# Per-group gather semaphores and a thinned set of cross-engine waits in the windowed GNN edge loop

A Trainium2 kernel in raw Bass, reviewed for correctness before it was run.

## The reference

~~~python
import numpy as np
import jax
import jax.numpy as jnp
def _softmax(x, axis=-1):
    return jax.nn.softmax(x, axis=axis)
def _gelu(x):
    return jax.nn.gelu(x, approximate=True)
def _silu(x):
    return jax.nn.silu(x)
def _sigmoid(x):
    return jax.nn.sigmoid(x)
def _layernorm(x, axis=-1, eps=1e-05):
    m = jnp.mean(x, axis=axis, keepdims=True)
    v = jnp.var(x, axis=axis, keepdims=True)
    return (x - m) / jnp.sqrt(v + eps)
def _scatter_add(tgt, idx, src, axis=0):
    return tgt.at[idx].add(src)
def _segment_sum(src, seg, n):
    return jax.ops.segment_sum(src, seg, n)
kernel_name = 'mk_gnn_resnorm_d1_gnn_r8_f50dca'
def setup_inputs(seed: int=0):
    np.random.seed(seed)
    _w = jnp.asarray
    def _rec_inputs():
        import jax
        import jax.numpy as jnp
        _gk = jax.random.key(seed)
        x = -0.0001006 + 1 * jax.random.normal(jax.random.fold_in(_gk, 1), (6250, 96), jnp.float32)
        src = jax.random.randint(jax.random.fold_in(_gk, 2), (100000,), 0, 6250, jnp.int32)
        dst = jnp.minimum((6250 * jax.random.uniform(jax.random.fold_in(_gk, 3), (100000,)) ** 2.0).astype(jnp.int32), 49999)
        _o = jnp.argsort(dst, stable=True)
        src = src[_o]
        dst = dst[_o]
        edge_attr_96 = 5.93493e-05 + 1.00006 * jax.random.normal(jax.random.fold_in(_gk, 11), (100000, 96), jnp.float32)
        return (x, src, dst, edge_attr_96)
    x, src, dst, edge_attr_96 = _rec_inputs()
    def _L0_gnn_setup():
        import jax, jax.numpy as jnp
        import numpy as np
        N_NODES = 6250
        N_EDGES = 100000
        IN_DIM = 96
        NUM_HEADS = 8
        HEAD_DIM = IN_DIM // NUM_HEADS
        key = jax.random.key(seed)
        ks = jax.random.split(key, 11)
        s = 1.0 / np.sqrt(IN_DIM)
        return {'x': jax.random.normal(ks[0], (N_NODES, IN_DIM), dtype=jnp.float32), 'edge_index': jax.random.randint(ks[1], (2, N_EDGES), 0, N_NODES, dtype=jnp.int64), 'edge_attr': jax.random.normal(ks[2], (N_EDGES, IN_DIM), dtype=jnp.float32), 'Wq': jax.random.normal(ks[3], (IN_DIM, IN_DIM), dtype=jnp.float32) * s, 'bq': jax.random.normal(ks[4], (IN_DIM,), dtype=jnp.float32) * s, 'Wk': jax.random.normal(ks[5], (IN_DIM, IN_DIM), dtype=jnp.float32) * s, 'bk': jax.random.normal(ks[6], (IN_DIM,), dtype=jnp.float32) * s, 'We': jax.random.normal(ks[7], (IN_DIM, IN_DIM), dtype=jnp.float32) * s, 'be': jax.random.normal(ks[8], (IN_DIM,), dtype=jnp.float32) * s, 'Wv': jax.random.normal(ks[9], (IN_DIM, IN_DIM), dtype=jnp.float32) * s, 'bv': jax.random.normal(ks[10], (IN_DIM,), dtype=jnp.float32) * s}
    _L0_gnn_all = _L0_gnn_setup()
    _L0_gnn_in = {k: v for k, v in _L0_gnn_all.items() if k in ('Wq', 'bq', 'Wk', 'bk', 'We', 'be', 'Wv', 'bv')}
    del _L0_gnn_all
    return {'x': x, 'src': src, 'dst': dst, 'edge_attr_96': edge_attr_96, 'L0_gnn_Wq': _L0_gnn_in['Wq'], 'L0_gnn_bq': _L0_gnn_in['bq'], 'L0_gnn_Wk': _L0_gnn_in['Wk'], 'L0_gnn_bk': _L0_gnn_in['bk'], 'L0_gnn_We': _L0_gnn_in['We'], 'L0_gnn_be': _L0_gnn_in['be'], 'L0_gnn_Wv': _L0_gnn_in['Wv'], 'L0_gnn_bv': _L0_gnn_in['bv']}
def reference(x, src, dst, edge_attr_96, L0_gnn_Wq, L0_gnn_bq, L0_gnn_Wk, L0_gnn_bk, L0_gnn_We, L0_gnn_be, L0_gnn_Wv, L0_gnn_bv):
    import jax
    import jax.numpy as jnp
    def _L0_gnn_ref(x, edge_index, edge_attr, Wq, bq, Wk, bk, We, be, Wv, bv):
        import jax, jax.numpy as jnp
        import numpy as np
        N_NODES = 6250
        N_EDGES = 100000
        IN_DIM = 96
        NUM_HEADS = 8
        HEAD_DIM = IN_DIM // NUM_HEADS
        N = x.shape[0]
        H, D = (NUM_HEADS, HEAD_DIM)
        Q_h = (x @ Wq + bq).reshape(N, H, D)
        K_h = (x @ Wk + bk).reshape(N, H, D)
        V_h = (x @ Wv + bv).reshape(N, H, D)
        E = (edge_attr @ We + be).reshape(-1, H, D)
        src_idx = edge_index[0]
        dst_idx = edge_index[1]
        src = K_h[src_idx]
        dest = Q_h[dst_idx]
        score = src * dest / jnp.sqrt(jnp.asarray(D, x.dtype))
        score = score * E
        score = jnp.exp(jnp.clip(score.sum(-1, keepdims=True), -5.0, 5.0))
        msg = V_h[src_idx] * score
        wV = jax.ops.segment_sum(msg, dst_idx, num_segments=N)
        Z = jax.ops.segment_sum(score, dst_idx, num_segments=N)
        h_out = wV / (Z + 1e-06)
        return h_out.reshape(N, H * D)
    edge_index = jnp.stack([src, dst])
    x = _layernorm(x + _L0_gnn_ref(x, edge_index, edge_attr_96, L0_gnn_Wq, L0_gnn_bq, L0_gnn_Wk, L0_gnn_bk, L0_gnn_We, L0_gnn_be, L0_gnn_Wv, L0_gnn_bv), axis=-1)
    return x
_drawn_inputs = setup_inputs
def setup_inputs(seed=0):
    import zlib
    import numpy as np
    out = dict(_drawn_inputs(seed))
    spreads = {}
    factors = {}
    for name, (base, spread) in spreads.items():
        noise = np.random.default_rng([zlib.crc32(name.encode()), seed]).standard_normal(out[name].shape)
        drawn = base * np.exp(spread * noise) if base else spread * noise
        out[name] = jnp.asarray(drawn.astype(out[name].dtype))
    for name, factor in factors.items():
        out[name] = (out[name] * factor).astype(out[name].dtype)
    return out
~~~

## The kernel before

This version passed the check below.

Parts that the change does not touch are left out, as marked.

~~~python
import math
from contextlib import ExitStack
import numpy as np
import concourse.bass as bass
from concourse import mybir
F32 = mybir.dt.float32
BF16 = mybir.dt.bfloat16
I32 = mybir.dt.int32
U32 = mybir.dt.uint32
ALU = mybir.AluOpType
ACT = mybir.ActivationFunctionType
AX_X = mybir.AxisListType.X
P = 128
N_NODES, N_EDGES = 6250, 100000
HEADS, HEAD_DIM = 8, 12
DIM = HEADS * HEAD_DIM
SUMS = DIM + HEADS
EPS_Z, EPS_NORM, CLIP = 1e-6, 1e-5, 5.0
GROUP_TILES = 4
GROUP = GROUP_TILES * P
GROUPS = -(-N_EDGES // GROUP)
TILES = -(-N_EDGES // P)
EDGES_PADDED = GROUPS * GROUP
PAIRS = GROUPS // 2
QUAD = 4
QUADS = GROUPS // QUAD
WINDOW = 80
EARLY = 9
IN_FLIGHT = 8
NODE_TILES = -(-N_NODES // P)
TABLE_TILES = NODE_TILES + 1
TABLE_ROWS = TABLE_TILES * P
STAGE = 10
STAGES = TABLE_TILES // STAGE
RING_TILES, UNITS_IN_RING = 20, 4
UNIT_FIRST = [*(t + u for t in range(0, TABLE_TILES, 10) for u in (0, 6)), TABLE_TILES]
UNITS = len(UNIT_FIRST) - 1
KVQ = 3 * DIM
SPAN = 512
SPANS = -(-(N_NODES + 1) // SPAN)
ACC_NODES = SPANS * SPAN
FINAL_TILES = 4
STEP_NODES = FINAL_TILES * P
LAST_TILES = 3
FIRST_TILES = [*range(0, NODE_TILES - LAST_TILES, FINAL_TILES), NODE_TILES - LAST_TILES, NODE_TILES]
STEPS = len(FIRST_TILES) - 1
FINAL_RING = 3
KV_RING, EA_RING, REL_RING, QWIN_RING, PICK_RING, MSG_RING = 16, 8, 8, 8, 4, 4
QE_RING = 3
EARLY_UNPACED = 13
PRODUCTS_AHEAD, PACED_BY_PRODUCTS = 4, 13 * GROUP_TILES
LEAD_FIRST, LEAD_LEAST, LEAD_FALLS_EVERY = 13, 4, 8
GENERAL, WINDOWED, STREAMED = 0, 1, 2
PICK_ROUNDS, COLS_ACT, COLS_DVE, LOADED = 4, 16, 16, 16
ON_ACT = PICK_ROUNDS * COLS_ACT
LOCAL_T = GROUP_TILES - 1
PICK_FIRST, LOCAL_SETTLE, LOCAL_LEAD, STAGED = 2, 3, 3, 8
LOCALS = (GROUPS - 2 - PICK_FIRST - PICK_ROUNDS - LOCAL_SETTLE - LOCAL_LEAD) // PICK_ROUNDS + 1
PRODUCTS_AT = [PICK_FIRST + (i + 1) * PICK_ROUNDS + LOCAL_SETTLE for i in range(LOCALS)]
LOCAL = [at + LOCAL_LEAD for at in PRODUCTS_AT]
NODES = "sources are node numbers below N_NODES"
IN_RANGE = "the least of node numbers below N_NODES, and of N_NODES where edges are padded"
FINISHED_AFTER = [math.ceil(N_EDGES / GROUP * math.sqrt(first * P / N_NODES) + 0.4) for first in FIRST_TILES[1:STEPS]]
TURNED, WEIGHED, SUMMED, ADDED = 2, 3, 5, 5
LAG_TRANSPOSE, LAG_DIVIDE, LAG_RSTD, LAG_SHIFT, LAG_NORMALISE = 7, 7, 8, 9, 10
STREAMED_STEPS = sum(after + LAG_NORMALISE < GROUPS + ADDED for after in FINISHED_AFTER)
def tiles_of(group):
    return min(GROUP_TILES, TILES - group * GROUP_TILES)
def gathered_before(group):
    return GROUP_TILES * group - sum(g < group for g in LOCAL)
def gathered_tiles(group):
    return tiles_of(group) - (group in LOCAL)
def pick_round(group):
    local, round_ = divmod(group - PICK_FIRST, PICK_ROUNDS)
    return (local, round_) if 0 <= local < LOCALS else (None, None)
def picked_by_act(round_):
    return range(round_ * COLS_ACT, (round_ + 1) * COLS_ACT)
def picked_by_dve(round_):
    return range(ON_ACT + round_ * COLS_DVE, min(P, ON_ACT + (round_ + 1) * COLS_DVE))
def product_at(group):
    return [(i, group - at) for i, at in enumerate(PRODUCTS_AT) if 0 <= group - at < 2]
def lead(group):
    return max(LEAD_LEAST, LEAD_FIRST - max(0, group - KV_RING) // LEAD_FALLS_EVERY)
def edges_in(tile):
    return min(P, N_EDGES - tile * P)
def steps_at(group, lag, streamed):
    return [s for s in range(STREAMED_STEPS) if FINISHED_AFTER[s] + lag == group] if streamed else []
def node_bank(step, streamed):
    return (FINISHED_AFTER[step] if streamed and step < STREAMED_STEPS else step) % 2
def in_drain(step, streamed):
    return streamed and step >= STREAMED_STEPS - 1
def steps_left(streamed):
    return range(STREAMED_STEPS if streamed else 0, STEPS)
def tiles_in(step):
    return FIRST_TILES[step + 1] - FIRST_TILES[step]
# ... lines 96 to 99 left out
def stores_before(step):
    return sum(len(stores_of(s)) for s in range(step % FINAL_RING, step, FINAL_RING))
def build(nc, xT, x_rows, src_cols, src_local, dst_cols, dst_rows, eaT, weights, biases, ones, out):
    assert GROUPS % QUAD == 0 and TABLE_TILES % STAGE == 0 and STAGE % 2 == 0
    assert all(UNIT_FIRST[u + UNITS_IN_RING] == UNIT_FIRST[u] + RING_TILES for u in range(UNITS - UNITS_IN_RING))
    assert all(first % 2 == 0 for first in UNIT_FIRST)
    assert N_NODES + WINDOW <= ACC_NODES and N_NODES + P <= TABLE_ROWS + 1
    assert all(FIRST_TILES[step] == min(step * FINAL_TILES, NODE_TILES - LAST_TILES)
               for step in range(STREAMED_STEPS + 1))
    assert PICK_ROUNDS * (COLS_ACT + COLS_DVE) >= P > PICK_ROUNDS * (COLS_ACT + COLS_DVE) - PICK_ROUNDS
    assert max(COLS_ACT, COLS_DVE) <= LOADED and STAGED * P == 2 * GROUP
    assert LOCAL_SETTLE >= TURNED + 1 and LOCAL_LEAD >= 2 and PICK_ROUNDS >= 2 and LOCAL_LEAD + ADDED < KV_RING
    assert EARLY <= min(LOCAL) and max(LOCAL) < GROUPS - 1
    assert STAGED * PICK_ROUNDS > 2 * PICK_ROUNDS + LOCAL_SETTLE + 2 * TURNED
    assert EA_RING == REL_RING == QWIN_RING and WINDOW <= P
    assert PICK_RING > ADDED - WEIGHED and MSG_RING >= ADDED - TURNED and QE_RING > TURNED
    assert FINISHED_AFTER[STREAMED_STEPS - 2] + LAG_DIVIDE < GROUPS + 1 == FINISHED_AFTER[STREAMED_STEPS - 1] + LAG_DIVIDE
# ... lines 117 to 120 left out
    kv_table = nc.dram_tensor("kv_table", [TABLE_ROWS, 2 * DIM], F32).ap()
    q_table = nc.dram_tensor("q_table", [TABLE_ROWS, DIM], F32).ap()
    rel_rows_dram = nc.dram_tensor("rel_rows_dram", [GROUPS, GROUP], BF16).ap()
    base_dram = nc.dram_tensor("base_dram", [GROUPS], F32).ap()
    span_dram = nc.dram_tensor("span_dram", [GROUPS], F32).ap()
    with ExitStack() as ctx:
        def sb(name, shape, dt):
            return ctx.enter_context(nc.sbuf_tensor(name, shape, dt))
        def two_banks(name):
            return ctx.enter_context(nc.psum_tensor(name, [P, 2, 512], F32))
        def sem(name):
            return ctx.enter_context(nc.semaphore(name))
# ... lines 133 to 182 left out
        qe_t = sb("qe_t", [DIM, QE_RING, GROUP], F32)
        clipped = sb("clipped", [P, 2, GROUP_TILES, HEADS], F32)
        acc_t = sb("acc_t", [SUMS, ACC_NODES], F32)
        rows_f = acc_t[0:PAIRS, 0:2 * GROUP].rearrange("p (j e) -> p j e", j=2)
# ... lines 187 to 189 left out
        g_q = sb("g_q", [P, GROUP_TILES, DIM], F32)
        g_pick = kv[:, EARLY:].rearrange("p s t d -> p (s t d)")[:, 0:GROUP_TILES * SPAN].rearrange(
            "p (t n) -> p t n", t=GROUP_TILES)
        z_inv = sb("z_inv", [P, FINAL_RING, FINAL_TILES, HEADS], F32)
# ... lines 194 to 204 left out
        score = ps_dve[:, 2 * P:2 * P + 2 * GROUP_TILES * HEADS].rearrange(
            "p (b t h) -> p b t h", b=2, t=GROUP_TILES)
        weight = ps_dve[:, 3 * P:3 * P + GROUP_TILES * HEADS].rearrange("p (t h) -> p t h", t=GROUP_TILES)
        l_x = [sem(f"l_x{i}") for i in range(STAGES)]
        l_w = sem("l_w")
# ... lines 210 to 231 left out
        t_copy = sem("t_copy")
        d_table = [sem(f"d_table{i}") for i in range(UNITS_IN_RING)]
        x_tr = sem("x_tr")
        x_copy = sem("x_copy")
        x_mm = sem("x_mm")
        x_kv = sem("x_kv")
        r_chain = sem("r_chain")
        r_store = sem("r_store")
        r_rel = sem("r_rel")
        r_load = sem("r_load")
        r_cols = sem("r_cols")
        r_ready = sem("r_ready")
        e_kv = [sem(f"e_kv{i}") for i in range(IN_FLIGHT)]
        e_ea = [sem(f"e_ea{i}") for i in range(EA_RING)]
        e_rel = [sem(f"e_rel{i}") for i in range(REL_RING)]
        e_qwin = [sem(f"e_qwin{i}") for i in range(QWIN_RING)]
        e_dist = sem("e_dist")
        e_pt = sem("e_pt")
        e_e = sem("e_e")
        e_q = sem("e_q")
        e_kq = sem("e_kq")
        e_copy = sem("e_copy")
        e_qe = sem("e_qe")
        e_turn = sem("e_turn")
        e_sum = sem("e_sum")
        e_clip = sem("e_clip")
        e_weight = sem("e_weight")
        e_exp = sem("e_exp")
        e_msg = sem("e_msg")
        e_seg = sem("e_seg")
        e_acc = sem("e_acc")
        g_free = sem("g_free")
        g_idx = sem("g_idx")
        g_step = sem("g_step")
        g_gather = sem("g_gather")
        g_ea = sem("g_ea")
        g_e = sem("g_e")
        g_clip = sem("g_clip")
        g_exp = sem("g_exp")
# ... lines 271 to 274 left out
        f_tr = sem("f_tr")
        f_z = sem("f_z")
        f_div = sem("f_div")
        f_hx = sem("f_hx")
        f_stats = sem("f_stats")
        f_moments = sem("f_moments")
        f_log = sem("f_log")
        f_rstd = sem("f_rstd")
        f_shift = sem("f_shift")
        f_y = sem("f_y")
        f_y_last = sem("f_y_last")
        f_out = [sem(f"f_out{i}") for i in range(FINAL_RING)]
        def landing_of(group, t):
            return e_kv[(gathered_before(group) + t) % IN_FLIGHT]
        def landed(gathered):
            return e_kv[gathered % IN_FLIGHT], 16 * (gathered // IN_FLIGHT + 1)
        def node_sums(step, streamed):
            bank = ps_eq[step - (STREAMED_STEPS - 1)] if in_drain(step, streamed) else ps_seg[node_bank(step, streamed)]
            return bank[:, WINDOW:WINDOW + FINAL_TILES * SUMS]
        def local_of(group):
            return ps_qe[group % 2][:, GROUP_TILES * DIM:][:, 0:DIM]
        early_cols = EARLY * GROUP_TILES
        kv_store = kv_table.rearrange("(t p) d -> p t d", p=P)
        q_store = q_table.rearrange("(t p) d -> p t d", p=P)
        def path_of(eng):
            eng.wait_ge(r_ready, 1)
            return eng.value_load(path_i[0:1, 0:1], min_val=GENERAL, max_val=STREAMED)
        def bases_of(engine, quad):
# ... lines 303 to 327 left out
        def _(sp):
# ... lines 329 to 341 left out
            for u in range(UNITS):
                first, end = UNIT_FIRST[u:u + 2]
                slot = first % RING_TILES
                staged = node_stage[:, slot:slot + end - first, :]
                sp.wait_ge(t_copy, end // 2)
                sp.dma_start(kv_store[:, first:end, :], staged[:, :, 0:2 * DIM]).then_inc(d_table[u % UNITS_IN_RING], 16)
# ... lines 348 to 354 left out
            def load_features(group):
                slot = group % EA_RING
                sp.dma_start(ea[0:DIM, slot, :], eaT[:, group * GROUP:(group + 1) * GROUP]).then_inc(e_ea[slot], 16)
            def load_rows(group):
                slot = group % REL_RING
                sp.dma_start(rel_bc[:, slot, :], rel_groups[group:group + 1, :].to_broadcast([WINDOW, GROUP])
                             ).then_inc(e_rel[slot], 16)
            def load_window(group, base):
                sp.dma_start(q_win[0:WINDOW, group % QWIN_RING, :], q_table[bass.ds(base, WINDOW), :]
# ... lines 364 to 369 left out
            def store_result(step):
# ... lines 371 to 375 left out
                for tile, n, rows in stores_of(step):
                    first = (FIRST_TILES[step] + tile) * P
                    sp.dma_start(out[first:first + (n - 1) * P + rows, :].rearrange("(t p) d -> p t d", p=rows),
                                 y[0:rows, slot, tile:tile + n, :]).then_inc(f_out[slot], 16)
            def load_x(step):
                slot, first, n = step % FINAL_RING, FIRST_TILES[step], tiles_in(step)
                if step >= FINAL_RING:
                    sp.wait_ge(f_out[slot], 16 * stores_before(step))
                sp.dma_start(y[:, slot, 0:n, :], x_rows.rearrange("(t p) d -> p t d", p=P)[:, first:first + n, :]
                             ).then_inc(l_xn[slot], 16)
            def all_stored():
                for slot in range(FINAL_RING):
                    sp.wait_ge(f_out[slot], 16 * sum(len(stores_of(s)) for s in range(slot, STEPS, FINAL_RING)))
            def windowed(streamed):
                all_tables_stored(sp)
                stored, loaded = 0, 0
                sp.wait_ge(c_zero, 3)
                for quad in range(QUADS):
                    for group, base in enumerate(bases_of(mybir.EngineType.SP, quad), quad * QUAD):
                        if group >= EA_RING:
                            sp.wait_ge(e_dist, group - REL_RING + 1)
                            load_rows(group)
                            sp.wait_ge(e_q, group - EA_RING + 1)
                            load_features(group)
                        load_window(group, base)
                    while quad >= 2 and loaded < min(stored + FINAL_RING, STEPS):
                        load_x(loaded)
                        loaded += 1
                    while (streamed and stored < STREAMED_STEPS
                           and FINISHED_AFTER[stored] + LAG_NORMALISE < QUAD * (quad - 2)):
                        store_result(stored)
                        stored += 1
# ... lines 408 to 412 left out
            def general():
                all_tables_stored(sp)
                for step in range(FINAL_RING):
                    load_x(step)
                for slot in range(EA_RING):
                    sp.wait_ge(e_ea[slot], 16)
                    sp.wait_ge(e_rel[slot], 16)
                with sp.Fori(0, GROUPS) as group:
                    sp.wait_ge(g_free, group + 1)
# ... lines 422 to 435 left out
        def _(pool):
            nc.gpsimd.memset(ident[:], 0.0).then_inc(c_id0, 1)
            pool.wait_ge(c_id0, 1)
            nc.gpsimd.affine_select(out=ident[:], in_=ident[:], compare_op=ALU.not_equal, fill=1.0, base=0,
                                    pattern=[[-1, P]], channel_multiplier=1).then_inc(c_ident, 1)
            nc.gpsimd.iota(iota_i[:], pattern=[[1, SPAN]], base=0, channel_multiplier=0).then_inc(c_iota, 1)
            nc.gpsimd.iota(part_i[:], pattern=[[1, 1]], base=0, channel_multiplier=1).then_inc(c_iota, 1)
            def gather(rows, table, group, t, semaphore):
                tile = group * GROUP_TILES + t
                n = edges_in(tile)
                pool.indirect_dma_start(rows[0:n, :], None, table,
                                        bass.IndirectOffsetOnAxis(ap=src_idx[0:n, tile:tile + 1], axis=0)
                                        ).then_inc(semaphore, 16)
            def room_for(gathered):
                if gathered >= IN_FLIGHT:
                    pool.wait_ge(*landed(gathered - IN_FLIGHT))
            def gather_early(groups):
                for group in groups:
                    for t in range(GROUP_TILES):
                        made = min((group * GROUP_TILES + t) * 5 // 4 - EARLY_UNPACED, TABLE_TILES // 2)
                        if made > 0:
                            pool.wait_ge(t_mm, made)
                        room_for(group * GROUP_TILES + t)
                        gather(kv[:, group, t, 0:DIM], x_rows, group, t, landing_of(group, t))
            def keep_pace(group, t):
                round_ = group - lead(group)
                if group * GROUP_TILES + t < PACED_BY_PRODUCTS:
                    pool.wait_ge(x_mm, min(2 * EARLY, PRODUCTS_AHEAD + (group - EARLY) * GROUP_TILES + t))
                if t == 1 and round_ >= ADDED:
                    pool.wait_ge(e_acc, round_ - ADDED + 1)
                if t == 2 and round_ + 1 >= 0:
                    pool.wait_ge(e_qe, round_ + 2)
                if t == 3 and round_ + 1 >= TURNED:
                    pool.wait_ge(e_kq, round_ + 1 - TURNED + 1)
            pool.wait_ge(l_src_early, 16)
            gather_early(range(EARLY - 1))
            path = path_of(pool)
            gather_early(range(EARLY - 1, EARLY))
            pool.wait_ge(l_src, 16)
            def windowed(streamed):
                all_tables_stored(pool)
                for group in range(EARLY, GROUPS):
                    slot = group % KV_RING
                    if group >= KV_RING:
                        pool.wait_ge(e_msg, group - KV_RING + 1)
                    for t in range(gathered_tiles(group)):
                        keep_pace(group, t)
                        room_for(gathered_before(group) + t)
                        gather(kv[:, slot, t, :], kv_table, group, t, landing_of(group, t))
            def general():
                all_tables_stored(pool)
                pool.wait_ge(l_dst, 16)
                pool.wait_ge(x_kv, 2 * EARLY)
                with pool.Fori(0, GROUPS) as group:
                    pool.wait_ge(g_free, group + 1)
                    cols = bass.ds(group * GROUP_TILES, GROUP_TILES)
                    nc.gpsimd.tensor_copy(g_src[:], src_idx[:, cols]).then_inc(g_idx, 1)
                    nc.gpsimd.tensor_copy(g_dst[:], dst_idx[:, cols]).then_inc(g_idx, 1)
                    pool.wait_ge(g_idx, group * 2 + 2)
                    pool.sem_inc(g_step, 1)
                    for t in range(GROUP_TILES):
                        pool.indirect_dma_start(
                            kv[:, 0, t, :], None, kv_table,
                            bass.IndirectOffsetOnAxis(ap=g_src[:, t:t + 1], axis=0)).then_inc(g_gather, 16)
                        pool.indirect_dma_start(
                            g_q[:, t, :], None, q_table,
                            bass.IndirectOffsetOnAxis(ap=g_dst[:, t:t + 1], axis=0)).then_inc(g_gather, 16)
            by_path(pool, path, windowed, general)
        @block.scalar
        def _(act):
            act.dma_start(rows_i[:], dst_rows).then_inc(l_rows, 16)
            act.dma_start(x_t[DIM:DIM + 1, :], ones[0:1, :]).then_inc(c_xones, 16)
            act.dma_start(dst_idx[:], dst_cols).then_inc(l_dst, 16)
            act.dma_start(early_t[DIM:DIM + 1, :, :], ones[0:1, 0:2 * GROUP]).then_inc(c_ones, 16)
            act.dma_start(src_row[:], src_local).then_inc(l_src_row, 16)
            nc.scalar.preload_act_table_set("natural_log_exp_and_others")
            for pair in range(TABLE_TILES // 2):
                tile = 2 * pair
                if tile in UNIT_FIRST[UNITS_IN_RING:]:
                    u = UNIT_FIRST.index(tile) - UNITS_IN_RING
                    act.wait_ge(d_table[u % UNITS_IN_RING], 32 * (u // UNITS_IN_RING + 1))
                act.wait_ge(t_mm, pair + 1)
                nc.scalar.copy(node_stage[:, tile % RING_TILES:tile % RING_TILES + 2, :], ps_table[pair % 4][:, :, 0:KVQ]
                               ).then_inc(t_copy, 1)
            def early_kv(group):
                for half in range(2):
                    act.wait_ge(x_mm, 2 * group + half + 1)
                    nc.scalar.copy(kv[:, group, 2 * half:2 * half + 2, :],
                                   ps_early_kv[(2 * group + half) % 4][:, 0:4 * DIM].rearrange(
                                       "p (t d) -> p t d", t=2)).then_inc(x_kv, 1)
            act.wait_ge(c_zero, 3)
            act.dma_start(ea[DIM:DIM + 1, :, :], ones[0:1, 0:EA_RING * GROUP]).then_inc(c_ones_ea, 16)
            for group in range(EARLY):
                early_kv(group)
            act.wait_ge(c_float, 2)
            path = path_of(act)
            def columns(group, first, end):
                local, round_ = pick_round(group)
# ... lines 534 to 536 left out
            def addresses(columns):
                for column in columns:
                    act.lower_ap(column)
            def copy_columns(group, picked):
                local, round_ = pick_round(group)
                if local is None:
                    return
                if local >= STAGED and round_ == 0:
                    act.wait_ge(n_kv, 2 * (local - STAGED + 1))
                for row, column in zip(picked_by_act(round_), picked):
                    last = nc.scalar.copy(staged(local, row), column)
                last.then_inc(c_cols_act, 1)
            def distances(group):
                n = tiles_of(group) * P
                slot = group % REL_RING
                act.wait_ge(e_rel[slot], 16 * (group // REL_RING + 1))
                if group >= 3:
                    act.wait_ge(e_q, group - 2)
                nc.scalar.activation(distance[:, group % 2, 0:n], rel_bc[:, slot, 0:n], ACT.Abs,
                                     bias=neg_part[0:WINDOW, :]).then_inc(e_dist, 1)
            def make_pick_t(group):
                n = tiles_of(group) * P
                act.wait_ge(e_dist, group + 1)
                nc.scalar.activation(pick_t[0:WINDOW, group % 3, 0:n], distance[:, group % 2, 0:n], ACT.Relu,
                                     bias=1.0, scale=-1.0).then_inc(e_pt, 1)
            def copy_features(group):
                n = tiles_of(group) * P
                act.wait_ge(e_e, group + 1)
                nc.scalar.copy(e_t[:, group % 2, 0:n], ps_eq[2 * group % 3][0:DIM, 0:n]).then_inc(e_copy, 1)
            def exponentials(group):
                n = tiles_of(group)
                act.wait_ge(e_clip, group + 1)
                nc.scalar.activation(weight[:, 0:n, :], clipped[:, group % 2, 0:n, :], ACT.Exp).then_inc(e_weight, 1)
                nc.scalar.activation(msg[:, group % MSG_RING, 0:n, DIM:SUMS], clipped[:, group % 2, 0:n, :], ACT.Exp
                                     ).then_inc(e_exp, 1)
            def deviations(step):
                s, n = step % FINAL_RING, tiles_in(step)
                act.wait_ge(f_moments, FIRST_TILES[step + 1])
                nc.scalar.activation(log_var[:, s, 0:n], moments[:, s, 0:n, 1], ACT.Ln, bias=eps_norm[:]
                                     ).then_inc(f_log, 1)
                act.wait_ge(f_log, step + 1)
                nc.scalar.activation(rstd[:, s, 0:n], log_var[:, s, 0:n], ACT.Exp, scale=-0.5).then_inc(f_rstd, 1)
            def normalise(step):
                s, n = step % FINAL_RING, tiles_in(step)
                act.wait_ge(f_shift, step + 1)
                if step >= FINAL_RING:
                    act.wait_ge(f_out[s], 16 * stores_before(step))
                for t in range(n):
                    last = nc.scalar.activation(y[:, s, t, :], h[:, s, t, :], ACT.Identity,
# ... lines 586 to 592 left out
            def windowed(streamed):
                act.wait_ge(l_src_row, 16)
                distances(0)
                make_pick_t(0)
# ... lines 597 to 620 left out
            def general():
                with act.Fori(0, GROUPS) as group:
                    act.wait_ge(g_clip, group + 1)
                    nc.scalar.activation(msg[:, 0, :, DIM:SUMS], clipped[:, 0], ACT.Exp).then_inc(g_exp, 1)
                finish_nodes(range(STEPS))
            by_path(act, path, windowed, general)
        @block.vector
        def _(dve):
# ... lines 629 to 682 left out
                                      ).then_inc(x_copy, 1)
            for group in range(EARLY):
                early_copy(group)
            dve.wait_ge(x_copy, EARLY)
            nc.vector.tensor_copy(window_iota, iota[:, 0:WINDOW]).then_inc(c_window, 1)
            dve.wait_ge(c_acc, 1)
            dve.wait_ge(c_window, 1)
            path = path_of(dve)
            def make_pick(group):
                n = tiles_of(group)
                if group >= ADDED - WEIGHED + 1:
                    dve.wait_ge(e_acc, group - (ADDED - WEIGHED))
                dve.wait_ge(e_weight, group + 1)
                rel = rel_f[:, group * GROUP_TILES:group * GROUP_TILES + n]
                nc.vector.tensor_tensor(pick[:, group % PICK_RING, 0:n, :],
                                        window_iota.unsqueeze(1).to_broadcast([P, n, WINDOW]),
                                        rel.unsqueeze(2).to_broadcast([P, n, WINDOW]), ALU.is_equal)
            def queries_times_features(group):
                n = tiles_of(group) * P
                dve.wait_ge(e_copy, group + 1)
                dve.wait_ge(e_q, group + 1)
                nc.vector.tensor_tensor(qe_t[:, group % QE_RING, 0:n], e_t[:, group % 2, 0:n],
                                        ps_eq[(2 * group + 1) % 3][0:DIM, 0:n], ALU.mult).then_inc(e_qe, 1)
            def times_keys(group):
                n, slot = tiles_of(group), group % KV_RING
                if group in LOCAL:
                    dve.wait_ge(n_kv, 2 * (LOCAL.index(group) + 1))
                for t in range(gathered_tiles(group)):
                    dve.wait_ge(*landed(gathered_before(group) + t))
                if group < EARLY:
                    dve.wait_ge(x_kv, 2 * group + 2)
                dve.wait_ge(e_turn, group + 1)
                for local, half in product_at(group):
                    if half == 0 and LOCAL[local] >= KV_RING:
                        dve.wait_ge(e_msg, LOCAL[local] - KV_RING + 1)
                    nc.vector.tensor_copy(kv[:, LOCAL[local] % KV_RING, LOCAL_T, half * DIM:(half + 1) * DIM],
                                          local_of(group)).then_inc(n_kv, 1)
                nc.vector.tensor_tensor(kq[:, group % 2, 0:n, :], kv[:, slot, 0:n, 0:DIM],
                                        ps_qe[group % 2][:, 0:n * DIM].rearrange("p (t d) -> p t d", t=n),
                                        ALU.mult).then_inc(e_kq, 1)
            def sum_heads(group):
# ... lines 724 to 728 left out
            def clip(group):
                n = tiles_of(group)
                dve.wait_ge(e_sum, group + 1)
                nc.vector.tensor_scalar(clipped[:, group % 2, 0:n, :], score[:, group % 2, 0:n, :],
                                        CLIP, -CLIP, ALU.min, ALU.max).then_inc(e_clip, 1)
            def weigh_v(group):
# ... lines 735 to 737 left out
                nc.vector.tensor_tensor(
                    m[:, :, 0:DIM].rearrange("p t (h d) -> p t h d", h=HEADS),
                    kv[:, group % KV_RING, 0:n, DIM:2 * DIM].rearrange("p t (h d) -> p t h d", h=HEADS),
                    weight[:, 0:n, :].unsqueeze(3).to_broadcast([P, n, HEADS, HEAD_DIM]), ALU.mult
                ).then_inc(e_msg, 1)
            bases = {}
            def load_bases(group):
                if 0 <= group < GROUPS and group % QUAD == 0:
                    bases.update(enumerate(bases_of(mybir.EngineType.DVE, group // QUAD), group))
            def accumulate(group):
# ... lines 748 to 881 left out
            def general():
# ... lines 883 to 886 left out
                with dve.Fori(0, GROUPS) as group:
# ... lines 888 to 894 left out
                    dve.wait_ge(g_gather, group * (32 * GROUP_TILES) + 32 * GROUP_TILES)
                    then(nc.vector.tensor_tensor(kq[:, 0], g_q[:], kv[:, 0, :, 0:DIM], ALU.mult))
                    dve.wait_ge(g_e, group + 1)
                    then(nc.vector.tensor_tensor(kq[:, 1], kq[:, 0], ps_eq[0][:, 0:GROUP_TILES * DIM].rearrange(
                        "p (t d) -> p t d", t=GROUP_TILES), ALU.mult))
                    then(nc.vector.tensor_reduce(score[:, 0], heads(kq[:, 1]), axis=AX_X, op=ALU.add))
                    then(nc.vector.tensor_scalar(clipped[:, 0], score[:, 0], CLIP, -CLIP, ALU.min, ALU.max))
                    dve.sem_inc(g_clip, 1)
                    dve.wait_ge(g_exp, group + 1)
                    m = msg[:, 0]
                    then(nc.vector.tensor_tensor(
                        heads(m[:, :, 0:DIM]), heads(kv[:, 0, :, DIM:2 * DIM]),
                        m[:, :, DIM:SUMS].unsqueeze(3).to_broadcast([P, GROUP_TILES, HEADS, HEAD_DIM]), ALU.mult))
                    for span in range(SPANS):
# ... lines 909 to 920 left out
        def _(pe):
            pe.wait_ge(c_xones, 16)
            pe.wait_ge(c_wq, 1)
            for tile in range(TABLE_TILES):
                pair, half = divmod(tile, 2)
                if tile % STAGE == 0:
                    pe.wait_ge(l_x[tile // STAGE], 16)
                if half == 0 and pair >= 4:
                    pe.wait_ge(t_copy, pair - 3)
                last = nc.tensor.matmul(ps_table[pair % 4][:, half, 0:KVQ], x_t[:, tile * P:(tile + 1) * P], w_kvq,
                                        start=True, stop=True)
                if half == 1:
                    last.then_inc(t_mm, 1)
            pe.wait_ge(c_ident, 1)
            def early_transpose(group):
                for t in range(GROUP_TILES):
                    pe.wait_ge(*landed(group * GROUP_TILES + t))
                if group >= 2:
                    pe.wait_ge(x_copy, group - 1)
                for t in range(GROUP_TILES):
                    last = nc.tensor.transpose(ps_early_t[group % 2][0:DIM, t * P:(t + 1) * P],
                                               kv[:, group, t, 0:DIM], ident[:])
                last.then_inc(x_tr, 1)
            def early_products(group):
                pe.wait_ge(x_copy, group + 1)
                for half in range(2):
                    if 2 * group + half >= 4:
                        pe.wait_ge(x_kv, 2 * group + half - 3)
                    for j in range(2):
# ... lines 950 to 961 left out
            pe.wait_ge(c_ones_ea, 16)
            path = path_of(pe)
            def features_and_queries(group):
                n = tiles_of(group) * P
                slot = group % QWIN_RING
                pe.wait_ge(e_ea[slot], 16 * (group // EA_RING + 1))
                if group >= 2:
                    pe.wait_ge(e_qe, group - 1)
                nc.tensor.matmul(ps_eq[2 * group % 3][0:DIM, 0:n], w_e,
                                 ea[:, slot, 0:n], start=True, stop=True
                                 ).then_inc(e_e, 1)
                pe.wait_ge(e_qwin[slot], 16 * (group // QWIN_RING + 1))
                pe.wait_ge(e_pt, group + 1)
                if group:
                    pe.wait_ge(e_copy, group)
                nc.tensor.matmul(ps_eq[(2 * group + 1) % 3][0:DIM, 0:n], q_win[:, slot, :], pick_t[:, group % 3, 0:n],
                                 start=True, stop=True).then_inc(e_q, 1)
            def local_product(group, local, half):
                if half == 0:
                    pe.wait_ge(c_cols_act, PICK_ROUNDS * (local + 1))
                    pe.wait_ge(c_cols_dve, PICK_ROUNDS * (local + 1))
                at = (local % STAGED) * P
                return nc.tensor.matmul(local_of(group), early_t[:].rearrange("p b e -> p (b e)")[:, at:at + P],
                                        w_all[0:DIM + 1, half * DIM:(half + 1) * DIM], start=True, stop=True)
            def turn(group):
                if group + TURNED >= GROUPS:
                    pe.wait_ge(e_qe, group + 1)
                if group >= 2:
# ... lines 990 to 1014 left out
            def sums_left(steps, streamed):
                for step in steps:
                    done = max(step - 1, steps[0])
                    if done and not streamed:
                        pe.wait_ge(f_div, done)
                    sums_by_node(step, streamed)
# ... lines 1021 to 1049 left out
def kernel(x, src, dst, edge_attr_96, L0_gnn_Wq, L0_gnn_bq, L0_gnn_Wk, L0_gnn_bk, L0_gnn_We, L0_gnn_be,
# ... lines 1051 to 1081 left out
    ap = {n: nc.dram_tensor(n, a.shape, mybir.dt.from_np(a.dtype), kind="ExternalInput").ap()
          for n, a in arrays.items()}
    out = nc.dram_tensor("out", [N_NODES, DIM], F32, kind="ExternalOutput").ap()
# ... lines 1085 to 1089 left out
~~~

## The change

The change lowers the number of semaphore waits that the engines' queues carry in the edge loop. Gathers of `kv` rows are counted per group on two alternating semaphores, so one wait covers all tiles of a group and at most two groups are in flight. Waits regarded as already implied are dropped: Pool's `e_msg` wait once the lead is short, `e_q` in `distances`, `e_pt` after the first group, and `e_weight` together with its semaphore.

~~~diff
--- before.py
+++ after.py
@@ -25,9 +25,9 @@
 QUAD = 4
 QUADS = GROUPS // QUAD
 WINDOW = 80
 EARLY = 9
-IN_FLIGHT = 8
+GROUPS_IN_FLIGHT = 2
 NODE_TILES = -(-N_NODES // P)
 TABLE_TILES = NODE_TILES + 1
 TABLE_ROWS = TABLE_TILES * P
 STAGE = 10
@@ -48,9 +48,9 @@
 KV_RING, EA_RING, REL_RING, QWIN_RING, PICK_RING, MSG_RING = 16, 8, 8, 8, 4, 4
 QE_RING = 3
 EARLY_UNPACED = 13
 PRODUCTS_AHEAD, PACED_BY_PRODUCTS = 4, 13 * GROUP_TILES
-LEAD_FIRST, LEAD_LEAST, LEAD_FALLS_EVERY = 13, 4, 8
+LEAD_FIRST, LEAD_LEAST, LEAD_FALLS_EVERY, LEAD_IMPLIES_SLOT = 13, 4, 8, 12
 GENERAL, WINDOWED, STREAMED = 0, 1, 2
 PICK_ROUNDS, COLS_ACT, COLS_DVE, LOADED = 4, 16, 16, 16
 ON_ACT = PICK_ROUNDS * COLS_ACT
 LOCAL_T = GROUP_TILES - 1
@@ -240,9 +240,9 @@
         r_rel = sem("r_rel")
         r_load = sem("r_load")
         r_cols = sem("r_cols")
         r_ready = sem("r_ready")
-        e_kv = [sem(f"e_kv{i}") for i in range(IN_FLIGHT)]
+        e_kv = [sem(f"e_kv{i}") for i in range(GROUPS_IN_FLIGHT)]
         e_ea = [sem(f"e_ea{i}") for i in range(EA_RING)]
         e_rel = [sem(f"e_rel{i}") for i in range(REL_RING)]
         e_qwin = [sem(f"e_qwin{i}") for i in range(QWIN_RING)]
         e_dist = sem("e_dist")
@@ -254,9 +254,8 @@
         e_qe = sem("e_qe")
         e_turn = sem("e_turn")
         e_sum = sem("e_sum")
         e_clip = sem("e_clip")
-        e_weight = sem("e_weight")
         e_exp = sem("e_exp")
         e_msg = sem("e_msg")
         e_seg = sem("e_seg")
         e_acc = sem("e_acc")
@@ -283,12 +282,13 @@
         f_shift = sem("f_shift")
         f_y = sem("f_y")
         f_y_last = sem("f_y_last")
         f_out = [sem(f"f_out{i}") for i in range(FINAL_RING)]
-        def landing_of(group, t):
-            return e_kv[(gathered_before(group) + t) % IN_FLIGHT]
-        def landed(gathered):
-            return e_kv[gathered % IN_FLIGHT], 16 * (gathered // IN_FLIGHT + 1)
+        def landing_of(group):
+            return e_kv[group % GROUPS_IN_FLIGHT]
+        def landed(group):
+            tiles = sum(gathered_tiles(g) for g in range(group % GROUPS_IN_FLIGHT, group + 1, GROUPS_IN_FLIGHT))
+            return e_kv[group % GROUPS_IN_FLIGHT], 16 * tiles
         def node_sums(step, streamed):
             bank = ps_eq[step - (STREAMED_STEPS - 1)] if in_drain(step, streamed) else ps_seg[node_bank(step, streamed)]
             return bank[:, WINDOW:WINDOW + FINAL_TILES * SUMS]
         def local_of(group):
@@ -445,19 +445,19 @@
                 n = edges_in(tile)
                 pool.indirect_dma_start(rows[0:n, :], None, table,
                                         bass.IndirectOffsetOnAxis(ap=src_idx[0:n, tile:tile + 1], axis=0)
                                         ).then_inc(semaphore, 16)
-            def room_for(gathered):
-                if gathered >= IN_FLIGHT:
-                    pool.wait_ge(*landed(gathered - IN_FLIGHT))
+            def room_for(group):
+                if group >= GROUPS_IN_FLIGHT:
+                    pool.wait_ge(*landed(group - GROUPS_IN_FLIGHT))
             def gather_early(groups):
                 for group in groups:
+                    room_for(group)
                     for t in range(GROUP_TILES):
                         made = min((group * GROUP_TILES + t) * 5 // 4 - EARLY_UNPACED, TABLE_TILES // 2)
                         if made > 0:
                             pool.wait_ge(t_mm, made)
-                        room_for(group * GROUP_TILES + t)
-                        gather(kv[:, group, t, 0:DIM], x_rows, group, t, landing_of(group, t))
+                        gather(kv[:, group, t, 0:DIM], x_rows, group, t, landing_of(group))
             def keep_pace(group, t):
                 round_ = group - lead(group)
                 if group * GROUP_TILES + t < PACED_BY_PRODUCTS:
                     pool.wait_ge(x_mm, min(2 * EARLY, PRODUCTS_AHEAD + (group - EARLY) * GROUP_TILES + t))
@@ -475,14 +475,14 @@
             def windowed(streamed):
                 all_tables_stored(pool)
                 for group in range(EARLY, GROUPS):
                     slot = group % KV_RING
-                    if group >= KV_RING:
+                    if group >= KV_RING and lead(group - 1) >= LEAD_IMPLIES_SLOT:
                         pool.wait_ge(e_msg, group - KV_RING + 1)
+                    room_for(group)
                     for t in range(gathered_tiles(group)):
                         keep_pace(group, t)
-                        room_for(gathered_before(group) + t)
-                        gather(kv[:, slot, t, :], kv_table, group, t, landing_of(group, t))
+                        gather(kv[:, slot, t, :], kv_table, group, t, landing_of(group))
             def general():
                 all_tables_stored(pool)
                 pool.wait_ge(l_dst, 16)
                 pool.wait_ge(x_kv, 2 * EARLY)
@@ -549,10 +549,8 @@
             def distances(group):
                 n = tiles_of(group) * P
                 slot = group % REL_RING
                 act.wait_ge(e_rel[slot], 16 * (group // REL_RING + 1))
-                if group >= 3:
-                    act.wait_ge(e_q, group - 2)
                 nc.scalar.activation(distance[:, group % 2, 0:n], rel_bc[:, slot, 0:n], ACT.Abs,
                                      bias=neg_part[0:WINDOW, :]).then_inc(e_dist, 1)
             def make_pick_t(group):
                 n = tiles_of(group) * P
@@ -565,9 +563,9 @@
                 nc.scalar.copy(e_t[:, group % 2, 0:n], ps_eq[2 * group % 3][0:DIM, 0:n]).then_inc(e_copy, 1)
             def exponentials(group):
                 n = tiles_of(group)
                 act.wait_ge(e_clip, group + 1)
-                nc.scalar.activation(weight[:, 0:n, :], clipped[:, group % 2, 0:n, :], ACT.Exp).then_inc(e_weight, 1)
+                nc.scalar.activation(weight[:, 0:n, :], clipped[:, group % 2, 0:n, :], ACT.Exp)
                 nc.scalar.activation(msg[:, group % MSG_RING, 0:n, DIM:SUMS], clipped[:, group % 2, 0:n, :], ACT.Exp
                                      ).then_inc(e_exp, 1)
             def deviations(step):
                 s, n = step % FINAL_RING, tiles_in(step)
@@ -691,9 +689,8 @@
             def make_pick(group):
                 n = tiles_of(group)
                 if group >= ADDED - WEIGHED + 1:
                     dve.wait_ge(e_acc, group - (ADDED - WEIGHED))
-                dve.wait_ge(e_weight, group + 1)
                 rel = rel_f[:, group * GROUP_TILES:group * GROUP_TILES + n]
                 nc.vector.tensor_tensor(pick[:, group % PICK_RING, 0:n, :],
                                         window_iota.unsqueeze(1).to_broadcast([P, n, WINDOW]),
                                         rel.unsqueeze(2).to_broadcast([P, n, WINDOW]), ALU.is_equal)
@@ -706,10 +703,9 @@
             def times_keys(group):
                 n, slot = tiles_of(group), group % KV_RING
                 if group in LOCAL:
                     dve.wait_ge(n_kv, 2 * (LOCAL.index(group) + 1))
-                for t in range(gathered_tiles(group)):
-                    dve.wait_ge(*landed(gathered_before(group) + t))
+                dve.wait_ge(*landed(group))
                 if group < EARLY:
                     dve.wait_ge(x_kv, 2 * group + 2)
                 dve.wait_ge(e_turn, group + 1)
                 for local, half in product_at(group):
@@ -932,10 +928,9 @@
                 if half == 1:
                     last.then_inc(t_mm, 1)
             pe.wait_ge(c_ident, 1)
             def early_transpose(group):
-                for t in range(GROUP_TILES):
-                    pe.wait_ge(*landed(group * GROUP_TILES + t))
+                pe.wait_ge(*landed(group))
                 if group >= 2:
                     pe.wait_ge(x_copy, group - 1)
                 for t in range(GROUP_TILES):
                     last = nc.tensor.transpose(ps_early_t[group % 2][0:DIM, t * P:(t + 1) * P],
@@ -970,11 +965,12 @@
                 nc.tensor.matmul(ps_eq[2 * group % 3][0:DIM, 0:n], w_e,
                                  ea[:, slot, 0:n], start=True, stop=True
                                  ).then_inc(e_e, 1)
                 pe.wait_ge(e_qwin[slot], 16 * (group // QWIN_RING + 1))
-                pe.wait_ge(e_pt, group + 1)
                 if group:
                     pe.wait_ge(e_copy, group)
+                else:
+                    pe.wait_ge(e_pt, 1)
                 nc.tensor.matmul(ps_eq[(2 * group + 1) % 3][0:DIM, 0:n], q_win[:, slot, :], pick_t[:, group % 3, 0:n],
                                  start=True, stop=True).then_inc(e_q, 1)
             def local_product(group, local, half):
                 if half == 0:
~~~

## The check

The check is the build for the chip, then a run in the instruction-level simulator with its race detector on. The run must end, and the outputs must be finite and agree with the reference within bounds. The ways it can end:

A. it passes
B. a data race: two accesses to the same memory (SBUF, PSUM or DRAM) that nothing orders, a PSUM bank conflict among them
C. a semaphore race: a wait that different increments can meet, or an increment or clear that is not ordered with a wait and can change what the wait sees
D. deadlock or hang: instructions wait on each other for ever, whether the build finds the cycle, the simulator stops, or the run times out
E. NaN or inf turns up in an output or on the way
F. wrong values: finite, but they differ from the reference by more than the check allows
G. a read of memory that was never written or still holds another tile's data, or an access out of bounds
H. the build refuses the kernel: no space, an operand or instruction that the hardware rules do not allow, or a check of the builder such as low-precision accumulation
I. the chip stops the program with an error

## The review, before the run

**Gather semaphores.** `GROUPS` is 196 and `LOCAL` is 12, 16, …, 192, all even. Group 195 has 2 tiles. `landed(12)` counts 6·4+3 = 27 tiles, or 432. The final totals are 346·16 = 5536 (even) and 390·16 = 6240 (odd). `room_for(group)` makes Pool wait for the whole of group−2 before anything else can increment that semaphore. Every wait asks for the full sum, so no partial mix of increments can meet it. DMAs finish without help from Pool, so no cycle appears. At most eight gathers are in flight, as before.

**Ring slot without `e_msg`.** Groups 16 to 32 keep the wait, because `lead(31)` is 12. From group 33 the lead L of group−1 is at most 11. `keep_pace(group-1, 2)` then waits for `e_qe >= group+1-L`, which means `queries_times_features(group-L)`. Earlier DVE rounds have finished by then, including `weigh_v(group-L-4)`, which is at least group−15. Group−16 is needed. A LOCAL group−1 skips t=3 but still reaches t=2. Safe.

**`distances` without `e_q`.** That wait guarded `pick_t[group % 3]` against the query product of group−3. `copy_features(group-2)` waits for `e_e >= group-1`, and PE issues that matmul after the query product of group−3. Safe if `copy_features(group-2)` precedes `make_pick_t(group)` on ACT. The loop is not shown, but this is the natural order.

**`e_pt` only for group 0.** `e_copy >= group` implies `pick_t(group)` if ACT issues `make_pick_t(group)` before `copy_features(group-1)`. The separate branch for group 0 fits that order. Plausible.

**`e_weight` removed.** This place deserves the least trust.

- `weight` and `score` are slices of `ps_dve`, at columns 384 and 256, so they share a 2 KiB bank. ACT writes `weight` there.
- `window_iota` is used without `[:]`, so it is a view. It is filled only after `dve.wait_ge(x_copy, EARLY)`, a wait that makes sense for reused PSUM. Three `ps_eq`, two `ps_qe`, two `ps_seg` and one `ps_dve` account for all eight banks. Only `ps_dve` has a natural free range of 80 columns. `make_pick` therefore very probably reads ACT's bank.
- `make_pick` uses no weights, so its old `e_weight` wait was most likely the bank guard. The Trainium skill's page "PSUM — Partial Sum Buffer" says that ScalarE and VectorE collide on one bank and quadrant even at different columns.
- `weigh_v` probably waits for `e_exp`, but `make_pick` appears to come first: it has no increment of its own, so PE must rely on the later `e_msg`.

In steady state another wait could stand in. At round R, `queries_times_features(R)` waits for `e_copy >= R+1`. If ACT copies features R after `exponentials(R-3)`, and DVE runs this call before `make_pick(R-3)`, the bank is ordered.

That cover ends with the edges. Rounds 196, 197 and 198 run `make_pick(193)`, `(194)` and `(195)` with no group R left, so no `e_copy` wait. `times_keys(194)` waits for the gather and `e_turn`; PE's drain wait there is `e_qe`, from DVE itself. The remaining `e_acc` wait is also DVE's own. The last two streamed steps finish after groups 186 and 190, so the `f_rstd` wait of the first falls in round 195 and that of the second only after `make_pick(195)`. Neither covers these weights. ACT's weight write after `e_clip` is then unordered with DVE's bank read. Other waits were given edge cases (`group + TURNED >= GROUPS`, `else: pe.wait_ge(e_pt, 1)`), but this one was not.

If `weigh_v` lacks the `e_exp` wait, its own read of `weight` is exposed in the same rounds.

**Other points.** Shapes, dtypes and arithmetic are untouched. No buffer loses its first write. The general path uses `g_gather` and is unaffected.

Chances: A 0.28, B 0.61, C 0.04, D 0.03, E 0.01, F 0.01, G 0.01, H 0.01, I 0.00.

Forecast: B

## The result

The version failed with a data race.

~~~text
PsumBankConflict: PSUM bank conflict (core 0): DVE READ(ps_last) and the earlier Activation WRITE(ps_last) both use PSUM bank 7, partitions 0-31, and nothing orders them: the earlier instruction is Activation instruction #64 and engine DVE is only synchronized with Activation instructions through #63. Two engines may not access one 2048-byte PSUM bank within the same 32-partition quadrant at the same time, reads included and whether or not their bytes overlap (here partitions 0-127 on Activation and 0-127 on DVE): the bank is one single-ported RAM per partition and the hardware does not arbitrate. On trn2 the NEFF runs to completion and NRT reports TRAINIUM_NC_ERROR_TYPE_PSUM_COLLISION (NRT_EXEC_COMPLETED_WITH_ERR, code 1004), a colliding read can return corrupted data and a colliding Activation or DVE write is mostly dropped; measured for every pairing of a PE write, an Activation read or write and a DVE read or write in one block, clean across quadrants and across banks. Order the two with a semaphore wait, or put them on different banks. (neuron-cc's scheduler fences such pairs, in a pass concourse does not run; Tile serializes the accesses to each PSUM bank.)
Prior Instruction I-10693 : ACT Activation wait:S[e_clip]>=1 out=[dt.float32@ps_last_set+896:[[1024, 128], [1, 32]]] in=[dt.float32@clipped_set:[[64, 128], [1, 32]], 0, 1, 0] func=ActivationFunctionType.Exp 
Current Instruction I-56834 : DVE TensorTensor out=[dt.float32@node_stage_set+3968:[[5760, 128], [1, 320]]] in=[dt.float32@ps_last_set+512:[[1024, 128], [0, 4], [1, 80]], dt.float32@rel_f_set:[[784, 128], [1, 4], [0, 80]]] op=AluOpType.is_equal 
~~~

## The repair

A later version passed the same check. Against the failing version:

~~~diff
--- before.py
+++ after.py
@@ -249,18 +249,19 @@
         e_pt = sem("e_pt")
         e_e = sem("e_e")
         e_q = sem("e_q")
         e_kq = sem("e_kq")
         e_copy = sem("e_copy")
         e_qe = sem("e_qe")
         e_turn = sem("e_turn")
         e_sum = sem("e_sum")
         e_clip = sem("e_clip")
+        e_weight = sem("e_weight")
         e_exp = sem("e_exp")
         e_msg = sem("e_msg")
         e_seg = sem("e_seg")
         e_acc = sem("e_acc")
         g_free = sem("g_free")
         g_idx = sem("g_idx")
         g_step = sem("g_step")
         g_gather = sem("g_gather")
         g_ea = sem("g_ea")
@@ -558,19 +559,19 @@
                 nc.scalar.activation(pick_t[0:WINDOW, group % 3, 0:n], distance[:, group % 2, 0:n], ACT.Relu,
                                      bias=1.0, scale=-1.0).then_inc(e_pt, 1)
             def copy_features(group):
                 n = tiles_of(group) * P
                 act.wait_ge(e_e, group + 1)
                 nc.scalar.copy(e_t[:, group % 2, 0:n], ps_eq[2 * group % 3][0:DIM, 0:n]).then_inc(e_copy, 1)
             def exponentials(group):
                 n = tiles_of(group)
                 act.wait_ge(e_clip, group + 1)
-                nc.scalar.activation(weight[:, 0:n, :], clipped[:, group % 2, 0:n, :], ACT.Exp)
+                nc.scalar.activation(weight[:, 0:n, :], clipped[:, group % 2, 0:n, :], ACT.Exp).then_inc(e_weight, 1)
                 nc.scalar.activation(msg[:, group % MSG_RING, 0:n, DIM:SUMS], clipped[:, group % 2, 0:n, :], ACT.Exp
                                      ).then_inc(e_exp, 1)
             def deviations(step):
                 s, n = step % FINAL_RING, tiles_in(step)
                 act.wait_ge(f_moments, FIRST_TILES[step + 1])
                 nc.scalar.activation(log_var[:, s, 0:n], moments[:, s, 0:n, 1], ACT.Ln, bias=eps_norm[:]
                                      ).then_inc(f_log, 1)
                 act.wait_ge(f_log, step + 1)
                 nc.scalar.activation(rstd[:, s, 0:n], log_var[:, s, 0:n], ACT.Exp, scale=-0.5).then_inc(f_rstd, 1)
@@ -684,18 +685,19 @@
             dve.wait_ge(x_copy, EARLY)
             nc.vector.tensor_copy(window_iota, iota[:, 0:WINDOW]).then_inc(c_window, 1)
             dve.wait_ge(c_acc, 1)
             dve.wait_ge(c_window, 1)
             path = path_of(dve)
             def make_pick(group):
                 n = tiles_of(group)
                 if group >= ADDED - WEIGHED + 1:
                     dve.wait_ge(e_acc, group - (ADDED - WEIGHED))
+                dve.wait_ge(e_weight, group + 1)
                 rel = rel_f[:, group * GROUP_TILES:group * GROUP_TILES + n]
                 nc.vector.tensor_tensor(pick[:, group % PICK_RING, 0:n, :],
                                         window_iota.unsqueeze(1).to_broadcast([P, n, WINDOW]),
                                         rel.unsqueeze(2).to_broadcast([P, n, WINDOW]), ALU.is_equal)
             def queries_times_features(group):
                 n = tiles_of(group) * P
                 dve.wait_ge(e_copy, group + 1)
                 dve.wait_ge(e_q, group + 1)
                 nc.vector.tensor_tensor(qe_t[:, group % QE_RING, 0:n], e_t[:, group % 2, 0:n],
~~~

## Which parts matter

Each of these was run through the same check:

- only the part of the repair at lines 258 to 258 (from `e_exp = sem("e_exp")`) of the failing version: failed with a data race, as before
- the repair without its part at lines 567 to 567 (from `nc.scalar.activation(weight[:, 0:n, :], clipped[:, group % 2, 0:n, :],`) of the failing version: deadlocked ("DeadlockException: Deadlock detected! / simulate(): machine quiescent with 25 timeline(s) still parked — deadlock: /   core 0 I-10702: parked on SemWait { wait: SyncWait { sync_type: semaphore, id: 180, ant_name: Some("e_clip"), wait_mode: sem_ge_imm, wait_value: Some(2), wait_reg: None }, receive_overhead_ns: 8 }")
- the repair without its part at lines 693 to 693 (from `rel = rel_f[:, group * GROUP_TILES:group * GROUP_TILES + n]`) of the failing version: failed with a data race, as before

## Why

**The fault.** `weight` and `window_iota` lie in one PSUM bank. The change removed the wait that kept ACT's write of the first apart from DVE's read of the second.

The message gives the addresses:

- Each `ps_last` row has 1024 fp32 columns, which is two banks of 512.
- The ACT write starts at column 896, or 384 = 3·P in the second bank, and covers 32 columns. That is `weight`, with `GROUP_TILES * HEADS` = 32.
- The DVE read starts at column 512, or 0 in that bank, and covers 80 columns broadcast over 4 tiles. That is `window_iota` in `make_pick`.

The bytes do not overlap. Both ranges are in bank 7 on partitions 0-127, and the rule forbids two engines to access them there at the same time.

**The trip.** It is group 0. The ACT instruction waits for `e_clip>=1`, which is `group + 1` with group 0. The `rel_f` operand starts at offset 0, which is `group * GROUP_TILES` with group 0.

**The order of events.**

1. DVE runs `clip(0)` and raises `e_clip`.
2. ACT meets `act.wait_ge(e_clip, group + 1)` and writes `weight` as its instruction #64. In the failing version this write raises no semaphore.
3. DVE reaches `make_pick(0)`. The one wait left there is under `if group >= ADDED - WEIGHED + 1`, that is, group ≥ 3. So the function waits for nothing at group 0. From group 3 it waits for `e_acc`, while the deleted wait was on ACT's own write.
4. DVE's earlier waits order it after ACT only through #63, one instruction short.

`make_pick` uses no weights. The deleted `dve.wait_ge(e_weight, group + 1)` therefore looked spare as a data dependence, yet it guarded the bank. The increment on ACT's second exponential, `e_exp`, did not help: DVE had not synchronized with #64, so it had not waited for that later increment either.

**The repair.** It restores three lines: the semaphore, the increment on the `weight` exponential and the wait in `make_pick`. The runs of parts show that the increment and the wait are needed together:

- With the declaration alone, the race is as before.
- Without the wait, the race is as before, because nothing on DVE uses the increment.
- Without the increment, the run deadlocks. In ACT's code `exponentials(0)` comes first. ACT then parks in `exponentials(1)` on `e_clip` ≥ 2, which `clip(1)` on DVE must supply. The fitting reading is that DVE stands before `clip(1)` at `make_pick(0)`, on an `e_weight` that nobody raises. DVE's parked instruction is not printed.

This cures the fault. DVE's read now starts only after ACT's write has completed, so the two cannot use the bank at once.

**Lines with no part in it.** The repaired version passed while keeping the per-group gather semaphores, the `LEAD_IMPLIES_SLOT` condition on `e_msg`, the removal of `e_q` from `distances`, and `e_pt` for group 0 only.

**Not settled.** The report names the first conflict only. It does not show which later groups also lacked order, nor whether `weigh_v` was covered by a wait of its own. Waiting for `e_exp` in `make_pick` might also serve; it was not run.

## On a chip

It could do harm on a chip. The Trainium skill's page "PSUM — Partial Sum Buffer" reports that overlapping ScalarE and VectorE accesses to one bank and quadrant raise `PSUM_COLLISION` even at disjoint columns, with reads mostly corrupted, so `pick` could be wrong; the tool message likewise says that a colliding read can return corrupted data. Whether the two accesses would meet in time on a chip is not shown.

## The review in hindsight

The review chose the right letter and the right cause. The deciding step was "`make_pick` uses no weights, so its old `e_weight` wait was most likely the bank guard", together with placing `window_iota` in the bank of `weight`.

It misplaced the event. "In steady state another wait could stand in" and "That cover ends with the edges" put the race in rounds 196 to 198. The run shows it at group 0, with DVE ordered only through the ACT instruction just before the write. The supposed `e_copy` cover therefore did not hold even on the first trip. The review stated that cover as conditional on a loop order that is left out, so the guess itself is no fault.

The weak point is that it worked out the last trips, where the supposed cover would end, and did not add that under another loop order no trip need be covered, the first included. The printed `if group >= ADDED - WEIGHED + 1` evaluates to group ≥ 3, so `make_pick(0)`, `(1)` and `(2)` have no wait at all in the failing version. From group 3 the wait is on `e_acc`, which the review took to be DVE's own, so it does not stand in for a wait on ACT's write either.

## What to carry to other kernels

Before removing a wait whose semaphore tracks data that the waiting function never reads, list what shares a PSUM bank with that function's operands. The wait may be the only thing keeping two engines off one bank, disjoint columns included. For each removed wait, name the remaining wait that reaches the same instruction on the other engine, and test it on the first and the last trips as well as in between, since conditions such as `group >= 3`, or groups that do not exist, switch waits off. A semaphore restored by half still fails: here the wait without its increment deadlocked, and the increment without its wait raced.
